# A change to a kernel

A Trainium2 kernel in raw Bass. Each change is traced through the code before it is run; then its result is given, and at the end why.

## The inputs

From the reference program:

~~~python
kernel_name = 'mk_flamingo_gated_d1_seqx_r4_973ce6'
~~~

The reference program's inputs, by name, type and shape:

~~~text
x: float32 [32, 256, 256]
ctx_1024: float32 [32, 256, 256]
g_xattn: float32 [1]
g_ffn: float32 [1]
L0_xattn_Wq: float32 [256, 256]
L0_xattn_bq: float32 [256]
L0_xattn_Wk: float32 [256, 256]
L0_xattn_bk: float32 [256]
L0_xattn_Wv: float32 [256, 256]
L0_xattn_bv: float32 [256]
L0_xattn_Wo: float32 [256, 256]
L0_xattn_bo: float32 [256]
L0_ffn_kernel: bfloat16 [256, 256]
L0_ffn_input_scale: float32 [1]
L0_ffn_kernel_scale: float32 [1]
L0_ffn_bias: bfloat16 [256]
~~~

## The kernel

This version passes the check below. Parts that the changes do not touch are left out, as marked.

~~~python
from contextlib import ExitStack
import concourse.bass as bass
from concourse import mybir
ALU = mybir.AluOpType
ACT = mybir.ActivationFunctionType
AX = mybir.AxisListType
BF16 = mybir.dt.bfloat16
F32 = mybir.dt.float32
I32 = mybir.dt.int32
P = 128
NB = 32
TOK = 256
E = 256
D = 16
NJ = E // D
EC = E // P
TT = TOK // P
TOPK = 64
GH = 8
GT = 2 * GH
RING = 4
OPS = 3
MASKS = 4
PARTS = 3
SPLITS = 96
EPS = 1e-5
BIG = 3.0e38
DROP = 2.0 ** 100
Q_LEVELS = (0, 0, 1, 1, 0, 2)
K_LEVELS = (0, 1, 0, 1, 2, 0)
ROUNDS = TOPK // 8
GUIDES = 3
AIM = 60.5
WINDOW = 8
START = 0.6745
SLOPE = 0.0115 / 2
ROOT_BITS = 532487669.0
NO_POINT = 1000.0
WIDE = ((0, 1, 2, 3), (6, 7, 8, 9), (12, 13, 14, 15))
NARROW = ((4, 5), (10, 11), ())
HEADS = ((0, 1, 2), (3, 4, 5), (6, 7))
QUARTER = 4
FINAL_BEFORE = (0, 14, 27)
FINAL = 45
MASK_LAG, MIX_LAG = 2, 4
def at(count):
    return max(count, 0) if isinstance(count, int) else count
def head_of(g, n):
    return 4 * (n % 4) + 2 * g + n // 4
def earlier(b, p, u, g, n, lag, before):
    if n >= lag:
        return b, p, u, g, n - lag
    if before:
        return (b, p, u, 0, n + GH - lag) if g else (b - 1, 1 - p, (u - 1) % OPS, 1, n + GH - lag)
    return None
def build(nc, x, ctx_in, g_x, g_f, Wq, bq, Wk, bk, Wv, bv, Wo, bo, fk, s_in, s_k, fb, out):
    with ExitStack() as stack:
        def sb(name, shape, dt=F32):
            return stack.enter_context(nc.sbuf_tensor(name, shape, dt))
        def ps(name, shape, dt=F32):
            return stack.enter_context(nc.psum_tensor(name, shape, dt))
        def sem(name):
            return stack.enter_context(nc.semaphore(name))
# ... lines 64 to 74 left out
        v_aug = [sb(f"v_aug{p}", [P, 2 * NJ, 2 * D]) for p in range(2)]
        score_sb = sb("score_sb", [P, RING, GT, TOK])
# ... lines 77 to 83 left out
        X = [sb(f"X{k}", [P, 2, GT]) for k in range(2)]
        A = [sb(f"A{k}", [P, 2, GT]) for k in range(2)]
        B = [sb(f"B{k}", [P, 2, GT]) for k in range(2)]
        AB = sb("AB", [P, 2, GT])
# ... lines 88 to 95 left out
        far = sb("far", [P, GT], I32)
        far_f = sb("far_f", [P, GT])
        both = sb("both", [P, GT], I32)
        act_junk = sb("act_junk", [P, GT, TOK], mybir.dt.int8)
        masked = sb("masked", [P, QUARTER, TOK])
        work = masked[:, 0:2, :]
        final_count = sb("final_count", [P, GT])
# ... lines 103 to 126 left out
        ones_r = sb("ones_r", [1, P])
        bv_row = sb("bv_row", [1, E])
        unfit = sb("unfit", [P, MASKS, 2, TOK], BF16)
        pT_sb = sb("pT_sb", [P, 2, 2 * TOK])
        o_sb = sb("o_sb", [P, NJ, 4 * D])
        attT = sb("attT", [P, EC, TOK])
        den_sb = sb("den_sb", [P, NJ * TOK // P])
# ... lines 134 to 170 left out
        ps_e = ps("ps_e", [P, 2, 512])
        ps_o = ps("ps_o", [P, 512])
        ps_a = ps("ps_a", [P, 512])
        ps_b = ps("ps_b", [P, 512])
# ... lines 175 to 203 left out
        s_thr = sem("thresholds_moved")
        s_cnt = sem("counted_by_scalar")
        s_fc = sem("final_counts_ready")
# ... lines 207 to 214 left out
        s_ge = sem("gauss_evacuated")
# ... lines 216 to 233 left out
        s_PT = sem("probs_ready")
# ... lines 235 to 238 left out
        s_PV = sem("values_mixed")
        s_O = sem("mixed_evacuated")
# ... lines 241 to 262 left out
        def carry(eng):
            eng.sem_inc(s_carrier, 1)
# ... lines 265 to 267 left out
        QK_MOVES = len(Q_LEVELS) * 16
        O_MOVES = (EC + 1) * 16
        V_MOVES = NJ * 16
        M_MOVES = 4 * PARTS * 16
        q_scr = nc.dram_tensor("q_scr", (3, E, TOK), BF16).ap()
        k_scr = nc.dram_tensor("k_scr", (3, E, TOK), BF16).ap()
        v_scr = nc.dram_tensor("v_scr", (TOK, E), F32).ap()
        o_scr = nc.dram_tensor("o_scr", (2 * D, NJ, TOK), F32).ap()
        r_scr = nc.dram_tensor("r_scr", (NJ, TOK), F32).ap()
        CONSTANTS = 34 + OPS
        def one_run(ap):
            return ap.rearrange("j (a k) -> (j a) k", k=NJ * TOK // P)
        def one(ap, b):
            return ap[bass.ds(b, 1)].rearrange("b p t e -> p (b t) e")
        def schedule(eng, batch):
            for b in range(4):
                batch(b, b % 2, b % OPS, lambda d, b=b: 0 <= b + d < NB)
            with eng.Fori(4, NB - 4, 2 * OPS) as start:
                i = nc.s_assert_within(start, 4, NB - 4 - 2 * OPS,
                                       skip_runtime_bounds_check_because="the loop's last start is one stride below its end")
                for k in range(2 * OPS):
                    batch(i + k, k % 2, (4 + k) % OPS, lambda d: True)
            for b in range(NB - 4, NB):
                batch(b, b % 2, b % OPS, lambda d, b=b: 0 <= b + d < NB)
# ... lines 292 to 390 left out
            def batch(b, p, u, has):
                if has(-2):
                    spread_reciprocals(b - 2)
                if has(3):
                    load_front(b + 3)
                move_maxima(b, u)
                if has(2):
                    move_operands(b + 2)
                if has(1):
                    move_values(b + 1, 1 - p)
                if has(-1):
                    move_out(b - 1)
                if has(-3):
                    store(b - 3, 1 - p)
                if has(-1):
                    sp.dma_start(x_res[1 - p][:], one(x_dram, b - 1)).then_inc(s_xr, 16)
# ... lines 407 to 551 left out
            def batch(b, p, u, has):
                gather_maxima(b, p)
                if has(-3):
                    round_tokens(b - 3, b + 2 if has(1) else NB)
                split_maxima(b)
                if has(-2):
                    normalise_attention(b - 2, p)
                if has(2):
                    split_operands(b + 2)
                    operands_by_head(b + 2, (u + 2) % OPS, 0)
                if has(-2):
                    second_layernorm(b - 2, p)
                if has(2):
                    operands_by_head(b + 2, (u + 2) % OPS, 1)
                if has(3):
                    front_layernorm(b + 3)
# ... lines 568 to 575 left out
        def _(pe):
# ... lines 577 to 586 left out
            def front_transposes(b, taken):
                pe.wait_ge(s_xn[0], b + 1)
                pe.wait_ge(s_mo, taken)
                pe.wait_ge(s_ctx, 16 * b + 16)
                pe.wait_ge(s_pv, at(b))
                pe.wait_ge(s_pe, at(2 * b))
                for dst, src in ((ps_a, xn_sb), (ps_b, ctx_sb)):
                    for c in range(EC):
                        for t in range(TT):
                            ins = nc.tensor.transpose(dst[:, c * TOK + t * P:c * TOK + t * P + P],
                                                      src[:, t, c * P:c * P + P], ident[:])
                ins.then_inc(s_ft, 1)
            def project(b, k, estimated):
                if k == 0:
                    pe.wait_ge(s_fe, 2 * b + 2)
                else:
                    pe.wait_ge(s_ge, estimated)
                dst, src = ((ps_a, xT), (ps_b, cT))[k]
                for oc in range(EC):
                    for ic in range(EC):
                        ins = nc.tensor.matmul(dst[:, oc * TOK:(oc + 1) * TOK], wT[k][:, ic, oc * P:oc * P + P],
                                               src[:, ic, :], start=(ic == 0), stop=(ic == EC - 1))
                ins.then_inc(s_fp, 1)
            def project_values(b):
                pe.wait_ge(s_pe, 2 * b + 1)
                for t in range(TT):
                    for ic in range(EC):
                        nc.tensor.matmul(ps_a[:, t * E:(t + 1) * E], cT[:, ic, t * P:(t + 1) * P], wT[2][:, ic, :],
                                         start=(ic == 0), stop=False)
                    ins = nc.tensor.matmul(ps_a[:, t * E:(t + 1) * E], ones_r[:], bv_row[:], start=False, stop=True)
                ins.then_inc(s_fv, 1)
            def key_moments(b):
                pe.wait_ge(s_ks, b + 1)
                pe.wait_ge(s_ge, at(2 * b - 2))
                for c in range(EC):
                    ins = nc.tensor.matmul(ps_mom, pick_dims[:], key_sums[:, :, c, :], start=(c == 0), stop=(c == EC - 1))
                ins.then_inc(s_mom, 1)
            def gauss(b, u, g, evacuated, projected):
                pe.wait_ge(s_W, b + 1)
                pe.wait_ge(s_fe, evacuated)
                pe.wait_ge(s_pe, projected)
                pe.wait_ge(s_ge, 2 * b + g)
                for n in range(GH):
                    h = head_of(g, n)
                    for jh in range(2):
                        t = 2 * n + jh
                        ins = nc.tensor.matmul(ps_b[:, (D + 1) * t:(D + 1) * (t + 1)],
                                               qs[u][0:D, h, 8 * jh:8 * jh + 8, :].rearrange("d j t -> d (j t)"),
                                               gauss_w[:, h, :], start=True, stop=True)
                ins.then_inc(s_gs, 1)
            def scores(b, u, g, n):
                H = 16 * b + GH * g + n
                h = head_of(g, n)
                if g == 0 and n == 0:
                    pe.wait_ge(s_qh, b + 1)
                    pe.wait_ge(s_kh, b + 1)
                pe.wait_ge(s_copied, at(H - 1))
                for jh in range(2):
                    ins = nc.tensor.matmul(ps_s[:, n % 2, jh * TOK:(jh + 1) * TOK],
                                           qs[u][0:SPLITS, h, 8 * jh:8 * jh + 8, :].rearrange("d j t -> d (j t)"),
                                           ks[u][0:SPLITS, h, :, :].rearrange("d j t -> d (j t)"), start=True, stop=True)
                ins.then_inc(s_S, 1)
            def exponents(b, p, u, g, n):
                H = 16 * b + GH * g + n
                h = head_of(g, n)
                if g == 0 and n == 0:
                    pe.wait_ge(s_mr, M_MOVES * (b + 1))
                pe.wait_ge(s_P, H + 1)
                pe.wait_ge(s_PT, at(H - 1))
                for kc in range(2):
                    nc.tensor.matmul(ps_e[:, n % 2, kc * TOK:(kc + 1) * TOK],
                                     ks[u][:, h, 8 * kc:8 * kc + 8, :].rearrange("d j t -> d (j t)"),
                                     qs[u][:, h, :, :].rearrange("d j t -> d (j t)"), start=True, stop=False)
                    for jh in range(2):
                        ins = nc.tensor.matmul(ps_e[:, n % 2, kc * TOK + jh * P:kc * TOK + jh * P + P],
                                               unfit[:, n % MASKS, jh, kc * P:kc * P + P], dropb[:], start=False, stop=(jh == 1))
                ins.then_inc(s_T, 1)
            def mix(b, p, u, g, n):
                H = 16 * b + GH * g + n
                c, half = n % 4, n // 4
                h = head_of(g, n)
                if g == 0 and n == 0:
                    pe.wait_ge(s_va, V_MOVES * (b + 1))
                pe.wait_ge(s_PT, H + 1)
                if c == 0:
                    pe.wait_ge(s_O, at(4 * b + 2 * g + half))
                for kc in range(2):
                    ins = nc.tensor.matmul(ps_o[32 * c:32 * c + 32, half * TOK:(half + 1) * TOK],
                                           v_aug[p][:, 2 * h + kc, :], pT_sb[:, n % 2, kc * TOK:(kc + 1) * TOK],
                                           start=(kc == 0), stop=(kc == 1), tile_position=(0, 32 * c))
                ins.then_inc(s_PV, 1)
            def out_project(b, sums):
                pe.wait_ge(s_norm, b + 1)
                pe.wait_ge(s_load, 2 * sums)
                pe.wait_ge(s_f, at(b))
                for t in range(TT):
                    for c in range(EC):
                        ins = nc.tensor.matmul(ps_x[:, t * E:(t + 1) * E], attT[:, c, t * P:t * P + P], wT[3][:, c, :],
                                               start=(c == 0), stop=(c == EC - 1))
                ins.then_inc(s_op, 1)
            def ffn_transposes(b, sums):
                pe.wait_ge(s_load, 2 * sums)
                pe.wait_ge(s_x1, b + 1)
                pe.wait_ge(s_q, b + 1)
                for c in range(EC):
                    for t in range(TT):
                        ins = nc.tensor.transpose(ps_xb[:, c * TOK + t * P:c * TOK + t * P + P],
                                                  xq_sb[:, t, c * P:c * P + P], identb[:])
                ins.then_inc(s_qt, 1)
            def ffn_matmul(b):
                pe.wait_ge(s_qe, b + 1)
                pe.wait_ge(s_kq, 1)
                for t in range(TT):
                    for c in range(EC):
                        ins = nc.tensor.matmul(ps_x[:, t * E:(t + 1) * E], xqT[:, c, t * P:t * P + P], kq_sb[:, c, :],
                                               start=(c == 0), stop=(c == EC - 1))
                ins.then_inc(s_fm, 1)
            def sum_unsure(i, updated, fed):
                pe.wait_ge(s_x1, at(updated))
                pe.wait_ge(s_f, at(fed))
                pe.wait_ge(s_flag, i + 1)
                nc.tensor.matmul(ps_x[0:1, 0:GT], ones_c[:], unsure_b[:], start=True, stop=True).then_inc(s_fsum, 1)
# ... lines 709 to 720 left out
                pe.wait_ge(s_mo, 1)
                gauss(0, 0, g, 4, 4)
            key_moments(1)
            scores(1, 1, 0, 0)
            def mix_stage(b, p, u, g, n, before):
                h = earlier(b, p, u, g, n, MASK_LAG, before)
                if h:
                    exponents(*h)
                h = earlier(b, p, u, g, n, MIX_LAG, before)
                if h:
                    mix(*h)
            def batch(b, p, u, has):
                for g in range(2):
                    mb, mp, mu, mg = (b - 1, 1 - p, (u - 1) % OPS, 1) if g == 0 else (b, p, u, 0)
                    mixes = g == 1 or has(-1)
                    if mixes:
                        sum_unsure(2 * mb + mg, b - 2, b - 2 if g else b - 3)
                    for n in range(GH):
                        if has(1) and (g, n) != (1, GH - 1):
                            scores(b + 1, (u + 1) % OPS, *divmod(GH * g + n + 1, GH))
                        if has(2) and (g, n) == (1, GH - 1):
                            scores(b + 2, (u + 2) % OPS, 0, 0)
                        if mixes:
                            mix_stage(mb, mp, mu, mg, n, has(-1))
                        if has(1) and (g, n) == (0, 0):
                            project_values(b + 1)
                        if has(2) and (g, n) == (0, 2):
                            front_transposes(b + 2, b + 2)
                        if has(2) and (g, n) == (0, 4):
                            project(b + 2, 0, 0)
                        if has(2) and (g, n) == (0, 6):
                            project(b + 2, 1, 2 * b + 3)
                        if has(-3) and (g, n) == (0, 3):
                            ffn_transposes(b - 3, 2 * b)
                        if has(-3) and (g, n) == (0, 5):
                            ffn_matmul(b - 3)
                        if has(-2) and (g, n) == (1, 2):
                            out_project(b - 2, 2 * b + 1)
                        if has(1) and n == 5:
                            gauss(b + 1, (u + 1) % OPS, g, 2 * b + 6 if has(2) else 2 * NB,
                                  2 * b + 4 + 2 * g if has(2) else 2 * NB)
                        if has(2) and (g, n) == (1, 7):
                            key_moments(b + 2)
            schedule(pe, batch)
            sum_unsure(2 * NB - 1, NB - 2, NB - 3)
            LAST = (NB - 1) % OPS
            for n in range(GH):
                mix_stage(NB - 1, 1, LAST, 1, n, True)
                if n == 3:
                    ffn_transposes(NB - 3, 2 * NB)
                if n == 5:
                    ffn_matmul(NB - 3)
                if n == 7:
                    out_project(NB - 2, 2 * NB)
            for n in range(GH - MASK_LAG, GH):
                exponents(NB - 1, 1, LAST, 1, n)
                mix(NB - 1, 1, LAST, 1, n - MASK_LAG)
            for n in range(GH - MASK_LAG, GH):
                mix(NB - 1, 1, LAST, 1, n)
            for b in (NB - 2, NB - 1):
                if b == NB - 1:
                    out_project(b, 2 * NB)
# ... lines 783 to 785 left out
        def _(act):
            for k in range(4):
                act.wait_ge(s_wps, k + 1)
                nc.scalar.copy(wT[k][:].rearrange("p c e -> p (c e)"), ps_a[:]).then_inc(s_wev, 1)
            act.wait_ge(s_small, 16 * 11)
            nc.scalar.activation(tg[:], gates[:], ACT.Tanh).then_inc(s_tanh, 1)
            def evacuate_front(b):
                act.wait_ge(s_ft, b + 1)
                act.wait_ge(s_fp, at(2 * b))
                act.wait_ge(s_fv, at(b))
                nc.scalar.copy(xT[:].rearrange("p c t -> p (c t)"), ps_a[:]).then_inc(s_fe, 1)
                nc.scalar.copy(cT[:].rearrange("p c t -> p (c t)"), ps_b[:]).then_inc(s_fe, 1)
            def evacuate_projection(b, k):
                act.wait_ge(s_fp, 2 * b + k + 1)
                act.wait_ge(s_sp, at(10 * (b - 1) + 5 + 5 * k))
                if k == 1:
                    act.wait_ge(s_ks, at(b))
                src = (ps_a, ps_b)[k]
                for c in range(EC):
                    ins = nc.scalar.activation(proj[k][:, c, :], src[:, c * TOK:(c + 1) * TOK], ACT.Identity,
                                               bias=b_col[:, k, c:c + 1], scale=(D ** -0.5 if k == 0 else 1.0))
                ins.then_inc(s_pe, 1)
            def evacuate_values(b):
                act.wait_ge(s_fv, b + 1)
                act.wait_ge(s_vd, at(16 * b))
                nc.scalar.copy(proj[2][:].rearrange("p t e -> p (t e)"), ps_a[:]).then_inc(s_pv, 1)
            def guide_counts(i, slot, r):
                act.wait_ge(s_cnt, at(GUIDES * i + r))
                act.wait_ge(s_fc, at(2 * (i - 1) + r))
                act.wait_ge(s_thr, GUIDES * i + r + 1)
                for t in range(GT):
                    ins = nc.scalar.activation(act_junk[:, t, :], score_sb[:, slot, t, :], ACT.Sign, scale=-1.0,
                                               bias=X[slot % 2][:, 0, t:t + 1], accum_out=count[slot % 2][:, t:t + 1])
                ins.then_inc(s_cnt, 1)
            def evacuate_moments(b):
                act.wait_ge(s_mom, b + 1)
                act.wait_ge(s_W, at(b))
                nc.scalar.copy(key_stats[:], ps_mom).then_inc(s_mo, 1)
            def evacuate_gauss(i):
                act.wait_ge(s_gs, i + 1)
                act.wait_ge(s_st, at(3 * i))
                act.wait_ge(s_fin, at(FINAL * (i - 2)))
                both = ps_b[:, 0:(D + 1) * GT].rearrange("p (t d) -> p t d", d=D + 1)
                nc.scalar.activation(gauss_sq, both[:, :, 0:D], ACT.Square)
                nc.scalar.copy(gauss_mean[:], both[:, :, D]).then_inc(s_ge, 1)
            def final_counts(i, slot, r, counted):
                act.wait_ge(s_fin, FINAL * i + 1)
                act.wait_ge(s_cnt, counted)
                for t in NARROW[r]:
                    ins = nc.scalar.activation(act_junk[:, t, :], score_sb[:, slot, t, :], ACT.Sign, scale=-1.0,
                                               bias=X[slot % 2][:, 0, t:t + 1], accum_out=final_count[:, t:t + 1])
                ins.then_inc(s_fc, 1)
            def masks_of(i, slot, n):
                H = GH * i + n
                act.wait_ge(s_sel, i + 1)
                act.wait_ge(s_T, at(H - MASKS + 1))
                for jh in range(2):
                    t = 2 * n + jh
                    ins = nc.scalar.activation(unfit[:, n % MASKS, jh, :], score_sb[:, slot, t, :], ACT.Relu, scale=-1.0,
                                               bias=thr[:, slot, t:t + 1])
                ins.then_inc(s_P, 1)
            def exps(i, n):
                H = GH * i + n
                act.wait_ge(s_T, H + 1)
                act.wait_ge(s_PV, at(H - 1))
                nc.scalar.activation(pT_sb[:, n % 2, :], ps_e[:, n % 2, :], ACT.Exp).then_inc(s_PT, 1)
            def evacuate_mixed(b, g, half):
                if g == 0 and half == 0:
                    act.wait_ge(s_Om, at(O_MOVES * b))
                act.wait_ge(s_PV, 16 * b + 8 * g + 4 * half + 4)
                q = 2 * g + half
                nc.scalar.copy(o_sb[:, :, D * q:D * q + D],
                               ps_o[:, half * TOK:(half + 1) * TOK].rearrange("p (j t) -> p j t", t=D)).then_inc(s_O, 1)
            def evacuate_quantised(b):
                act.wait_ge(s_qt, b + 1)
                act.wait_ge(s_fm, at(b))
                nc.scalar.copy(xqT[:].rearrange("p c t -> p (c t)"), ps_xb).then_inc(s_qe, 1)
            def evacuate_ffn(b):
                act.wait_ge(s_fm, b + 1)
                act.wait_ge(s_fb, at(b))
                nc.scalar.activation(f_sb[:].rearrange("p t e -> p (t e)"), ps_x[:], ACT.Copy, scale=oscl[:]).then_inc(s_f, 1)
            act.wait_ge(s_init, 3)
            act.wait_ge(s_id, CONSTANTS)
# ... lines 869 to 871 left out
                evacuate_projection(b, 1)
                if b == 0:
                    evacuate_values(0)
            def mixing(b, p, u, g, n, before):
                if n % 4 == 0 and before:
                    done = earlier(b, p, u, g, n, GH, before)
                    evacuate_mixed(done[0], done[3], n // 4)
                h = earlier(b, p, u, g, n, MIX_LAG, before)
                if h:
                    exps(2 * h[0] + h[3], h[4])
            def batch(b, p, u, has):
                for g in range(2):
                    mb, mp, mu, mg = (b - 1, 1 - p, (u - 1) % OPS, 1) if g == 0 else (b, p, u, 0)
                    mixes = g == 1 or has(-1)
                    guided = g == 0 or has(1)
                    for r in range(GUIDES):
                        if guided:
                            guide_counts(2 * b + g + 1, (2 * p + g + 1) % RING, r)
                        if NARROW[r]:
                            final_counts(2 * b + g, 2 * p + g, r, GUIDES * (2 * b + g + 1) + (r + 1 if guided else 0))
                        if has(1) and (g, r) == (0, 0):
                            evacuate_moments(b + 1)
                        if has(1) and r == GUIDES - 1:
                            evacuate_gauss(2 * (b + 1) + g)
                        for n in HEADS[r]:
                            if mixes:
                                masks_of(2 * mb + mg, 2 * mp + mg, n)
                                mixing(mb, mp, mu, mg, n, has(-1))
                            if has(1) and (g, n) == (0, 2):
                                evacuate_values(b + 1)
                            if has(2) and (g, n) == (0, 4):
                                evacuate_front(b + 2)
                            if has(2) and (g, n) == (0, 6):
                                evacuate_projection(b + 2, 0)
                            if has(2) and (g, n) == (1, 0):
                                evacuate_projection(b + 2, 1)
                            if has(-3) and (g, n) == (0, 5):
                                evacuate_quantised(b - 3)
                            if has(-3) and (g, n) == (0, 7):
                                evacuate_ffn(b - 3)
            evacuate_moments(0)
            for g in range(2):
                evacuate_gauss(g)
            for r in range(GUIDES):
                guide_counts(0, 0, r)
            schedule(act, batch)
            LAST = (NB - 1) % OPS
            for n in range(GH):
                masks_of(2 * NB - 1, RING - 1, n)
                mixing(NB - 1, 1, LAST, 1, n, True)
                if n == 5:
                    evacuate_quantised(NB - 3)
                if n == 7:
                    evacuate_ffn(NB - 3)
            evacuate_mixed(NB - 1, 1, 0)
            for n in range(GH - MIX_LAG, GH):
                exps(2 * NB - 1, n)
            evacuate_mixed(NB - 1, 1, 1)
            for b in (NB - 2, NB - 1):
                evacuate_quantised(b)
                evacuate_ffn(b)
        @block.vector
        def _(dve):
# ... lines 935 to 978 left out
            def copy_scores(i, slot, n, jh):
                H = GH * i + n
# ... lines 981 to 987 left out
            def sum_keys(b):
                dve.wait_ge(s_sq, b + 1)
                carry(dve)
                nc.vector.tensor_reduce(key_sums[:, 0], proj[1][:].rearrange("p c (h t) -> p c h t", t=D), AX.X, ALU.add)
                nc.vector.tensor_reduce(key_sums[:, 1], rest[:].rearrange("p c (h t) -> p c h t", t=D), AX.X,
                                        ALU.add).then_inc(s_ks, 1)
            def root(dst, src):
                return nc.vector.tensor_scalar(dst.bitcast(I32), src.bitcast(I32), 0.5, ROOT_BITS, ALU.mult, ALU.add)
            def weigh_keys(b):
                dve.wait_ge(s_mo, b + 1)
                carry(dve)
                dve.wait_ge(s_gs, at(2 * b))
                carry(dve)
                nc.vector.tensor_tensor(key_var[:], key_stats[:, 0:NJ], key_stats[:, 0:NJ], ALU.mult).then_inc(s_wd, 1)
                nc.vector.tensor_copy(gauss_w[:, :, D], key_stats[:, 0:NJ])
                dve.wait_ge(s_wd, 4 * b + 1)
                carry(dve)
                nc.vector.tensor_tensor(key_var[:], key_stats[:, NJ:2 * NJ], key_var[:], ALU.subtract).then_inc(s_wd, 1)
                dve.wait_ge(s_wd, 4 * b + 2)
                carry(dve)
                nc.vector.tensor_scalar(key_var[:], key_var[:], 0.0, None, ALU.max).then_inc(s_wd, 1)
                dve.wait_ge(s_wd, 4 * b + 3)
                carry(dve)
                root(key_var[:], key_var[:]).then_inc(s_wd, 1)
                dve.wait_ge(s_wd, 4 * b + 4)
                carry(dve)
                spreads = key_var[:].rearrange("d (h o) -> d h o", o=1).to_broadcast([D, NJ, D])
                unit_d = ident[0:D, 0:D].rearrange("d (o e) -> d o e", o=1).to_broadcast([D, NJ, D])
                nc.vector.tensor_tensor(gauss_w[:, :, 0:D], spreads, unit_d, ALU.mult).then_inc(s_W, 1)
            def start_thresholds(i, slot):
                x = X[slot % 2]
                sd = spread[slot % 2]
                dve.wait_ge(s_copied, GH * i + GH)
                carry(dve)
                dve.wait_ge(s_ge, i + 1)
                carry(dve)
                dve.wait_ge(s_thr, at(GUIDES * i))
                carry(dve)
                dve.wait_ge(s_fc, at(2 * (i - 1)))
                carry(dve)
                nc.vector.tensor_reduce(variance[:], gauss_sq, AX.X, ALU.add).then_inc(s_st, 1)
                nc.vector.memset(A[slot % 2][:], NO_POINT)
                nc.vector.memset(B[slot % 2][:], -NO_POINT)
                dve.wait_ge(s_st, 3 * i + 1)
                carry(dve)
                root(sd[:], variance[:]).then_inc(s_st, 1)
                dve.wait_ge(s_st, 3 * i + 2)
                carry(dve)
                nc.vector.scalar_tensor_tensor(x[:, 0, :], sd[:], START, gauss_mean[:], ALU.mult, ALU.add).then_inc(s_st, 1)
                dve.wait_ge(s_st, 3 * i + 3)
                carry(dve)
                dve.sem_inc(s_thr, 1)
            def update_thresholds(i, slot, r):
                x = X[slot % 2]
                lo_side, hi_side = A[slot % 2], B[slot % 2]
                off = x[:, 1:2, :].to_broadcast([P, 2, GT])
                dve.wait_ge(s_cnt, GUIDES * i + r + 1)
                carry(dve)
                nc.vector.tensor_tensor(x[:, 1, :], aim[:], count[slot % 2][:], ALU.subtract).then_inc(s_upd, 1)
                yield
# ... lines 1048 to 1092 left out
            def final_tiles(i, slot, r):
# ... lines 1094 to 1122 left out
                if narrow:
                    dve.wait_ge(s_fin, base + len(narrow))
                    carry(dve)
                    for k, t in enumerate(narrow):
                        nc.vector.max(following[:, t, 1:], masked[:, k, :]).then_inc(s_fin, 1)
            def final_thresholds(i, slot):
                base = FINAL * i + 36
                by_scalar = final_count[:, 4:].rearrange("p (a t) -> p a t", t=6)[:, :, 0:2]
                dve.wait_ge(s_fc, 2 * i + 2)
                carry(dve)
                dve.wait_ge(s_fin, base)
                carry(dve)
                nc.vector.tensor_scalar(by_scalar, by_scalar, -0.5, TOK / 2, ALU.mult, ALU.add).then_inc(s_fin, 1)
                nc.vector.tensor_tensor(s65[:], following[:, :, 1], following[:, :, 0], ALU.is_ge).then_inc(s_fin, 1)
                yield
                dve.wait_ge(s_fin, base + 2)
                carry(dve)
                nc.vector.scalar_tensor_tensor(s64[:], s65[:], 4.0 * TOK, final_count[:],
                                               ALU.mult, ALU.add).then_inc(s_fin, 1)
                counts = s64[:].rearrange("p (t o) -> p t o", o=1).to_broadcast([P, GT, WINDOW])
                places = ranks[:].rearrange("p (o r) -> p o r", o=1).to_broadcast([P, GT, WINDOW])
                yield
                dve.wait_ge(s_fin, base + 3)
                carry(dve)
                nc.vector.tensor_tensor(place[:], counts, places, ALU.is_equal).then_inc(s_fin, 1)
                yield
                dve.wait_ge(s_fin, base + 4)
                carry(dve)
                nc.vector.tensor_tensor(pick[:], place[:], following[:, :, 0:WINDOW], ALU.mult).then_inc(s_fin, 1)
                nc.vector.tensor_tensor(pick65[:], place[:], following[:, :, 1:1 + WINDOW], ALU.mult).then_inc(s_fin, 1)
                yield
                dve.wait_ge(s_fin, base + 6)
                carry(dve)
                nc.vector.tensor_reduce(s64[:], pick[:], AX.X, ALU.add).then_inc(s_fin, 1)
                nc.vector.tensor_reduce(s65[:], pick65[:], AX.X, ALU.add).then_inc(s_fin, 1)
                yield
                dve.wait_ge(s_fin, base + 8)
                carry(dve)
                nc.vector.tensor_copy(thr[:, slot, :], s64[:]).then_inc(s_fin, 1)
                nc.vector.scalar_tensor_tensor(unsure_b[:], s65[:], 0.0, s64[:], ALU.max, ALU.is_ge).then_inc(s_flag, 1)
# ... lines 1163 to 1277 left out
            def batch(b, p, u, has):
                for g in range(2):
# ... lines 1280 to 1286 left out
                    def copy(n, jh):
                        if has(1):
                            copy_scores(i + 2, fresh, n, jh)
                    for r in range(GUIDES):
# ... lines 1291 to 1304 left out
                            weigh_keys(b + 1)
                        if has(2) and (g, r) == (1, 2):
                            sum_keys(b + 2)
                        next(finals)
                        copy(HEADS[r][1], 0)
                        copy(HEADS[r][1], 1)
                        next(finals, None)
                        if last and has(1):
                            start_thresholds(i + 2, fresh)
                        steps = update_thresholds(i + 1, ahead, r) if guided else iter(())
                        ending = final_thresholds(i, slot) if last else iter(())
                        next(steps, None)
                        for jh in range(2):
                            next(ending, None)
                            next(steps, None)
                        for jh in range(2):
                            next(ending, None)
                            if not last:
                                copy(HEADS[r][2], jh)
                            next(steps, None)
                        for _ in ending:
                            next(steps, None)
                        for _ in steps:
# ... lines 1328 to 1355 left out
INS = ['x', 'ctx_1024', 'g_xattn', 'g_ffn', 'L0_xattn_Wq', 'L0_xattn_bq', 'L0_xattn_Wk', 'L0_xattn_bk', 'L0_xattn_Wv',
       'L0_xattn_bv', 'L0_xattn_Wo', 'L0_xattn_bo', 'L0_ffn_kernel', 'L0_ffn_input_scale', 'L0_ffn_kernel_scale',
       'L0_ffn_bias']
def kernel(**inputs):
# ... lines 1360 to 1365 left out
    for name in INS:
        a = _np.ascontiguousarray(inputs[name])
        arrays[f"in_{name}"] = a
        args.append(nc.dram_tensor(f"in_{name}", a.shape, _mybir.dt.from_np(a.dtype), kind="ExternalInput").ap())
    args.append(nc.dram_tensor("out_0", (NB, TOK, E), F32, kind="ExternalOutput").ap())
# ... lines 1371 to 1374 left out
~~~

## The check

Each version is built for the chip and then run in the instruction-level simulator with its race detector on. The run must end, and the outputs must be finite and agree with the reference within bounds. A version can fail by a data race, a semaphore race, a deadlock, NaN or inf, wrong values, a read of memory that it has not written, or a refusal by the build. The simulator fills memory that was never written with NaN and refuses most reads of bytes that still belong to an earlier tile. The race detector takes semaphore waits and drains, with what follows from them, as order. Queue order serves between TensorE's matmuls and transposes, except in the row-tile case below; on another engine it does not order a compute instruction's write after an earlier compute instruction's read, whatever the distance. It also counts as data races, when nothing orders them, two engines on one PSUM bank and 32-partition quadrant, reads included; two matmuls from different row tiles of one tiling mode into one bank and quadrant; and two Pool instructions in which different Q7 cores both read or both write the same 16 partitions, the cores being counted from each operand's start partition. A wait on an engine's compute instruction covers its earlier compute instructions. Most reads of SBUF or PSUM bytes last written under another tensor's name are refused, padding included.

## Change 1, to the kernel above

~~~diff
--- before.py
+++ after.py
@@ -42,7 +42,11 @@
 QUARTER = 4
 FINAL_BEFORE = (0, 14, 27)
 FINAL = 45
-MASK_LAG, MIX_LAG = 2, 4
+MIX_LAG = 3
+QUAD = 4
+PAIR = 2
+JUNK = 4
+THIRDS = ((0, 1, 2, 3, 4), (5, 6, 7, 8, 9), (10, 11, 12, 13, 14, 15))
 def at(count):
     return max(count, 0) if isinstance(count, int) else count
 def head_of(g, n):
@@ -96,7 +100,7 @@
         far = sb("far", [P, GT], I32)
         far_f = sb("far_f", [P, GT])
         both = sb("both", [P, GT], I32)
-        act_junk = sb("act_junk", [P, GT, TOK], mybir.dt.int8)
+        act_junk = sb("act_junk", [P, JUNK, TOK], mybir.dt.int8)
         masked = sb("masked", [P, QUARTER, TOK])
         work = masked[:, 0:2, :]
         final_count = sb("final_count", [P, GT])
@@ -127,7 +131,7 @@
         ones_r = sb("ones_r", [1, P])
         bv_row = sb("bv_row", [1, E])
         unfit = sb("unfit", [P, MASKS, 2, TOK], BF16)
-        pT_sb = sb("pT_sb", [P, 2, 2 * TOK])
+        pT_sb = sb("pT_sb", [P, QUAD, 2 * TOK])
         o_sb = sb("o_sb", [P, NJ, 4 * D])
         attT = sb("attT", [P, EC, TOK])
         den_sb = sb("den_sb", [P, NJ * TOK // P])
@@ -661,20 +665,22 @@
                         ins = nc.tensor.matmul(ps_e[:, n % 2, kc * TOK + jh * P:kc * TOK + jh * P + P],
                                                unfit[:, n % MASKS, jh, kc * P:kc * P + P], dropb[:], start=False, stop=(jh == 1))
                 ins.then_inc(s_T, 1)
-            def mix(b, p, u, g, n):
-                H = 16 * b + GH * g + n
-                c, half = n % 4, n // 4
-                h = head_of(g, n)
-                if g == 0 and n == 0:
+            def mix(b, p, u, g, pair):
+                H = 16 * b + GH * g + PAIR * pair
+                half = pair // 2
+                if g == 0 and pair == 0:
                     pe.wait_ge(s_va, V_MOVES * (b + 1))
-                pe.wait_ge(s_PT, H + 1)
-                if c == 0:
-                    pe.wait_ge(s_O, at(4 * b + 2 * g + half))
+                pe.wait_ge(s_PT, H + PAIR)
+                pe.wait_ge(s_O, at(4 * b + 2 * g + half))
                 for kc in range(2):
-                    ins = nc.tensor.matmul(ps_o[32 * c:32 * c + 32, half * TOK:(half + 1) * TOK],
-                                           v_aug[p][:, 2 * h + kc, :], pT_sb[:, n % 2, kc * TOK:(kc + 1) * TOK],
-                                           start=(kc == 0), stop=(kc == 1), tile_position=(0, 32 * c))
-                ins.then_inc(s_PV, 1)
+                    for k in range(PAIR):
+                        n = PAIR * pair + k
+                        c = n % QUAD
+                        ins = nc.tensor.matmul(ps_o[32 * c:32 * c + 32, half * TOK:(half + 1) * TOK],
+                                               v_aug[p][:, 2 * head_of(g, n) + kc, :],
+                                               pT_sb[:, c, kc * TOK:(kc + 1) * TOK],
+                                               start=(kc == 0), stop=(kc == 1), tile_position=(0, 32 * c))
+                ins.then_inc(s_PV, PAIR)
             def out_project(b, sums):
                 pe.wait_ge(s_norm, b + 1)
                 pe.wait_ge(s_load, 2 * sums)
@@ -721,62 +727,74 @@
                 pe.wait_ge(s_mo, 1)
                 gauss(0, 0, g, 4, 4)
             key_moments(1)
-            scores(1, 1, 0, 0)
-            def mix_stage(b, p, u, g, n, before):
-                h = earlier(b, p, u, g, n, MASK_LAG, before)
-                if h:
-                    exponents(*h)
-                h = earlier(b, p, u, g, n, MIX_LAG, before)
-                if h:
-                    mix(*h)
             def batch(b, p, u, has):
                 for g in range(2):
                     mb, mp, mu, mg = (b - 1, 1 - p, (u - 1) % OPS, 1) if g == 0 else (b, p, u, 0)
                     mixes = g == 1 or has(-1)
-                    if mixes:
-                        sum_unsure(2 * mb + mg, b - 2, b - 2 if g else b - 3)
-                    for n in range(GH):
-                        if has(1) and (g, n) != (1, GH - 1):
-                            scores(b + 1, (u + 1) % OPS, *divmod(GH * g + n + 1, GH))
-                        if has(2) and (g, n) == (1, GH - 1):
-                            scores(b + 2, (u + 2) % OPS, 0, 0)
-                        if mixes:
-                            mix_stage(mb, mp, mu, mg, n, has(-1))
-                        if has(1) and (g, n) == (0, 0):
-                            project_values(b + 1)
-                        if has(2) and (g, n) == (0, 2):
-                            front_transposes(b + 2, b + 2)
-                        if has(2) and (g, n) == (0, 4):
-                            project(b + 2, 0, 0)
-                        if has(2) and (g, n) == (0, 6):
-                            project(b + 2, 1, 2 * b + 3)
-                        if has(-3) and (g, n) == (0, 3):
-                            ffn_transposes(b - 3, 2 * b)
-                        if has(-3) and (g, n) == (0, 5):
-                            ffn_matmul(b - 3)
-                        if has(-2) and (g, n) == (1, 2):
-                            out_project(b - 2, 2 * b + 1)
-                        if has(1) and n == 5:
+                    def lagged(n):
+                        return earlier(mb, mp, mu, mg, n, MIX_LAG, has(-1)) if mixes else None
+                    def taken(n):
+                        if lagged(n):
+                            exponents(*lagged(n))
+                    def next_scores(n):
+                        if has(1):
+                            scores(b + 1, (u + 1) % OPS, g, n)
+                    for r in range(GUIDES):
+                        taken(HEADS[r][0])
+                        next_scores(HEADS[r][0])
+                        next_scores(HEADS[r][1])
+                        taken(HEADS[r][1])
+                        if has(1) and r == 2:
                             gauss(b + 1, (u + 1) % OPS, g, 2 * b + 6 if has(2) else 2 * NB,
                                   2 * b + 4 + 2 * g if has(2) else 2 * NB)
-                        if has(2) and (g, n) == (1, 7):
+                        if r == 0 and mixes:
+                            sum_unsure(2 * mb + mg, b - 2, b - 2 if g else b - 3)
+                        if r < 2:
+                            next_scores(HEADS[r][2])
+                            taken(HEADS[r][2])
+                        if has(1) and (g, r) == (0, 0):
+                            project_values(b + 1)
+                        if has(2) and (g, r) == (0, 1):
+                            front_transposes(b + 2, b + 2)
+                        if has(2) and (g, r) == (0, 2):
+                            project(b + 2, 0, 0)
+                        if has(2) and (g, r) == (1, 0):
+                            project(b + 2, 1, 2 * b + 3)
+                        if has(-2) and (g, r) == (1, 1):
+                            out_project(b - 2, 2 * b + 1)
+                        if has(2) and (g, r) == (1, 2):
                             key_moments(b + 2)
+                        if r == 0 and mixes and has(-1):
+                            mix(b - 1, 1 - p, (u - 1) % OPS, g, 2)
+                            mix(b - 1, 1 - p, (u - 1) % OPS, g, 3)
+                        if r == 1 and mixes:
+                            mix(mb, mp, mu, mg, 0)
+                        if r == 2 and mixes:
+                            mix(mb, mp, mu, mg, 1)
+                        if has(-3) and (g, r) == (0, 1):
+                            ffn_transposes(b - 3, 2 * b)
+                        if has(-3) and (g, r) == (0, 2):
+                            ffn_matmul(b - 3)
             schedule(pe, batch)
             sum_unsure(2 * NB - 1, NB - 2, NB - 3)
             LAST = (NB - 1) % OPS
-            for n in range(GH):
-                mix_stage(NB - 1, 1, LAST, 1, n, True)
+            for n in range(GH + MIX_LAG):
+                if n >= MIX_LAG:
+                    h = NB - 1, 1, LAST, 1, n - MIX_LAG
+                else:
+                    h = NB - 1, 1, LAST, 0, GH + n - MIX_LAG
+                exponents(*h)
+                if n == 2:
+                    mix(NB - 1, 1, LAST, 0, 2)
+                    mix(NB - 1, 1, LAST, 0, 3)
+                if n in (4, 6, 8, 10):
+                    mix(NB - 1, 1, LAST, 1, n // 2 - 2)
                 if n == 3:
                     ffn_transposes(NB - 3, 2 * NB)
                 if n == 5:
                     ffn_matmul(NB - 3)
                 if n == 7:
                     out_project(NB - 2, 2 * NB)
-            for n in range(GH - MASK_LAG, GH):
-                exponents(NB - 1, 1, LAST, 1, n)
-                mix(NB - 1, 1, LAST, 1, n - MASK_LAG)
-            for n in range(GH - MASK_LAG, GH):
-                mix(NB - 1, 1, LAST, 1, n)
             for b in (NB - 2, NB - 1):
                 if b == NB - 1:
                     out_project(b, 2 * NB)
@@ -809,14 +827,15 @@
                 act.wait_ge(s_fv, b + 1)
                 act.wait_ge(s_vd, at(16 * b))
                 nc.scalar.copy(proj[2][:].rearrange("p t e -> p (t e)"), ps_a[:]).then_inc(s_pv, 1)
-            def guide_counts(i, slot, r):
-                act.wait_ge(s_cnt, at(GUIDES * i + r))
-                act.wait_ge(s_fc, at(2 * (i - 1) + r))
-                act.wait_ge(s_thr, GUIDES * i + r + 1)
-                for t in range(GT):
-                    ins = nc.scalar.activation(act_junk[:, t, :], score_sb[:, slot, t, :], ACT.Sign, scale=-1.0,
+            def guide_counts(i, slot, r, tiles):
+                for t in tiles:
+                    if t == 0:
+                        act.wait_ge(s_thr, GUIDES * i + r + 1)
+                        act.wait_ge(s_fc, at(4 * (i - 1) + 2 * r))
+                    act.wait_ge(s_cnt, at(GT * (GUIDES * i + r) + t - JUNK + 1))
+                    ins = nc.scalar.activation(act_junk[:, t % JUNK, :], score_sb[:, slot, t, :], ACT.Sign, scale=-1.0,
                                                bias=X[slot % 2][:, 0, t:t + 1], accum_out=count[slot % 2][:, t:t + 1])
-                ins.then_inc(s_cnt, 1)
+                    ins.then_inc(s_cnt, 1)
             def evacuate_moments(b):
                 act.wait_ge(s_mom, b + 1)
                 act.wait_ge(s_W, at(b))
@@ -832,9 +851,9 @@
                 act.wait_ge(s_fin, FINAL * i + 1)
                 act.wait_ge(s_cnt, counted)
                 for t in NARROW[r]:
-                    ins = nc.scalar.activation(act_junk[:, t, :], score_sb[:, slot, t, :], ACT.Sign, scale=-1.0,
+                    ins = nc.scalar.activation(act_junk[:, t % JUNK, :], score_sb[:, slot, t, :], ACT.Sign, scale=-1.0,
                                                bias=X[slot % 2][:, 0, t:t + 1], accum_out=final_count[:, t:t + 1])
-                ins.then_inc(s_fc, 1)
+                    ins.then_inc(s_fc, 1)
             def masks_of(i, slot, n):
                 H = GH * i + n
                 act.wait_ge(s_sel, i + 1)
@@ -847,8 +866,8 @@
             def exps(i, n):
                 H = GH * i + n
                 act.wait_ge(s_T, H + 1)
-                act.wait_ge(s_PV, at(H - 1))
-                nc.scalar.activation(pT_sb[:, n % 2, :], ps_e[:, n % 2, :], ACT.Exp).then_inc(s_PT, 1)
+                act.wait_ge(s_PV, at(H - QUAD + 1))
+                nc.scalar.activation(pT_sb[:, n % QUAD, :], ps_e[:, n % 2, :], ACT.Exp).then_inc(s_PT, 1)
             def evacuate_mixed(b, g, half):
                 if g == 0 and half == 0:
                     act.wait_ge(s_Om, at(O_MOVES * b))
@@ -872,60 +891,64 @@
                 evacuate_projection(b, 1)
                 if b == 0:
                     evacuate_values(0)
-            def mixing(b, p, u, g, n, before):
-                if n % 4 == 0 and before:
-                    done = earlier(b, p, u, g, n, GH, before)
-                    evacuate_mixed(done[0], done[3], n // 4)
-                h = earlier(b, p, u, g, n, MIX_LAG, before)
-                if h:
-                    exps(2 * h[0] + h[3], h[4])
             def batch(b, p, u, has):
                 for g in range(2):
                     mb, mp, mu, mg = (b - 1, 1 - p, (u - 1) % OPS, 1) if g == 0 else (b, p, u, 0)
                     mixes = g == 1 or has(-1)
                     guided = g == 0 or has(1)
+                    def taken(n):
+                        h = earlier(mb, mp, mu, mg, n, MIX_LAG, has(-1)) if mixes else None
+                        if h:
+                            exps(2 * h[0] + h[3], h[4])
                     for r in range(GUIDES):
-                        if guided:
-                            guide_counts(2 * b + g + 1, (2 * p + g + 1) % RING, r)
-                        if NARROW[r]:
-                            final_counts(2 * b + g, 2 * p + g, r, GUIDES * (2 * b + g + 1) + (r + 1 if guided else 0))
+                        for k in range(3):
+                            if k < len(HEADS[r]):
+                                taken(HEADS[r][k])
+                            elif has(1):
+                                evacuate_gauss(2 * (b + 1) + g)
+                            if guided:
+                                guide_counts(2 * b + g + 1, (2 * p + g + 1) % RING, r, THIRDS[k])
                         if has(1) and (g, r) == (0, 0):
                             evacuate_moments(b + 1)
-                        if has(1) and r == GUIDES - 1:
-                            evacuate_gauss(2 * (b + 1) + g)
-                        for n in HEADS[r]:
-                            if mixes:
+                        if r < 2 and mixes and has(-1):
+                            evacuate_mixed(b - 1, g, r)
+                        if NARROW[r]:
+                            final_counts(2 * b + g, 2 * p + g, r, GT * (GUIDES * (2 * b + g + 1) + (r + 1 if guided else 0)))
+                        if mixes:
+                            for n in HEADS[r]:
                                 masks_of(2 * mb + mg, 2 * mp + mg, n)
-                                mixing(mb, mp, mu, mg, n, has(-1))
-                            if has(1) and (g, n) == (0, 2):
-                                evacuate_values(b + 1)
-                            if has(2) and (g, n) == (0, 4):
-                                evacuate_front(b + 2)
-                            if has(2) and (g, n) == (0, 6):
-                                evacuate_projection(b + 2, 0)
-                            if has(2) and (g, n) == (1, 0):
-                                evacuate_projection(b + 2, 1)
-                            if has(-3) and (g, n) == (0, 5):
-                                evacuate_quantised(b - 3)
-                            if has(-3) and (g, n) == (0, 7):
-                                evacuate_ffn(b - 3)
+                        if has(1) and (g, r) == (0, 0):
+                            evacuate_values(b + 1)
+                        if has(2) and (g, r) == (0, 1):
+                            evacuate_front(b + 2)
+                        if has(2) and (g, r) == (0, 2):
+                            evacuate_projection(b + 2, 0)
+                        if has(2) and (g, r) == (1, 0):
+                            evacuate_projection(b + 2, 1)
+                        if has(-3) and (g, r) == (0, 1):
+                            evacuate_quantised(b - 3)
+                        if has(-3) and (g, r) == (0, 2):
+                            evacuate_ffn(b - 3)
             evacuate_moments(0)
             for g in range(2):
                 evacuate_gauss(g)
             for r in range(GUIDES):
-                guide_counts(0, 0, r)
+                guide_counts(0, 0, r, range(GT))
             schedule(act, batch)
-            LAST = (NB - 1) % OPS
-            for n in range(GH):
-                masks_of(2 * NB - 1, RING - 1, n)
-                mixing(NB - 1, 1, LAST, 1, n, True)
+            for n in range(GH + MIX_LAG):
+                if n < GH:
+                    masks_of(2 * NB - 1, RING - 1, n)
+                exps(2 * NB - 1 if n >= MIX_LAG else 2 * NB - 2, (n - MIX_LAG) % GH)
+                if n == 0:
+                    evacuate_mixed(NB - 1, 0, 0)
+                if n == 3:
+                    evacuate_mixed(NB - 1, 0, 1)
+                if n == 7:
+                    evacuate_mixed(NB - 1, 1, 0)
                 if n == 5:
                     evacuate_quantised(NB - 3)
                 if n == 7:
                     evacuate_ffn(NB - 3)
-            evacuate_mixed(NB - 1, 1, 0)
-            for n in range(GH - MIX_LAG, GH):
-                exps(2 * NB - 1, n)
             evacuate_mixed(NB - 1, 1, 1)
             for b in (NB - 2, NB - 1):
                 evacuate_quantised(b)
@@ -1023,7 +1046,7 @@
                 carry(dve)
                 dve.wait_ge(s_thr, at(GUIDES * i))
                 carry(dve)
-                dve.wait_ge(s_fc, at(2 * (i - 1)))
+                dve.wait_ge(s_fc, at(4 * (i - 1)))
                 carry(dve)
                 nc.vector.tensor_reduce(variance[:], gauss_sq, AX.X, ALU.add).then_inc(s_st, 1)
                 nc.vector.memset(A[slot % 2][:], NO_POINT)
@@ -1041,7 +1064,7 @@
                 x = X[slot % 2]
                 lo_side, hi_side = A[slot % 2], B[slot % 2]
                 off = x[:, 1:2, :].to_broadcast([P, 2, GT])
-                dve.wait_ge(s_cnt, GUIDES * i + r + 1)
+                dve.wait_ge(s_cnt, GT * (GUIDES * i + r + 1))
                 carry(dve)
                 nc.vector.tensor_tensor(x[:, 1, :], aim[:], count[slot % 2][:], ALU.subtract).then_inc(s_upd, 1)
                 yield
@@ -1128,7 +1151,7 @@
             def final_thresholds(i, slot):
                 base = FINAL * i + 36
                 by_scalar = final_count[:, 4:].rearrange("p (a t) -> p a t", t=6)[:, :, 0:2]
-                dve.wait_ge(s_fc, 2 * i + 2)
+                dve.wait_ge(s_fc, 4 * i + 4)
                 carry(dve)
                 dve.wait_ge(s_fin, base)
                 carry(dve)
@@ -1305,23 +1328,18 @@
                             weigh_keys(b + 1)
                         if has(2) and (g, r) == (1, 2):
                             sum_keys(b + 2)
-                        next(finals)
                         copy(HEADS[r][1], 0)
                         copy(HEADS[r][1], 1)
+                        next(finals)
+                        if not last:
+                            copy(HEADS[r][2], 0)
+                            copy(HEADS[r][2], 1)
                         next(finals, None)
                         if last and has(1):
                             start_thresholds(i + 2, fresh)
                         steps = update_thresholds(i + 1, ahead, r) if guided else iter(())
                         ending = final_thresholds(i, slot) if last else iter(())
                         next(steps, None)
-                        for jh in range(2):
-                            next(ending, None)
-                            next(steps, None)
-                        for jh in range(2):
-                            next(ending, None)
-                            if not last:
-                                copy(HEADS[r][2], jh)
-                            next(steps, None)
                         for _ in ending:
                             next(steps, None)
                         for _ in steps:
~~~

### Trace

1. Hunks in order.
 - Constants: `MASK_LAG` goes, `MIX_LAG = 3`, and `QUAD`, `PAIR`, `JUNK`, `THIRDS` arrive.
 - `act_junk` shrinks to 4 slots and `pT_sb` grows to 4 slots (4 KiB more, about 3 KiB saved in junk).
 - `mix` handles a pair of heads: `ps_o`, `s_PT`, `s_O`, `s_PV` by 2.
 - PE `batch` and tail: new order of scores, exponents, gauss, projections, `key_moments`, mixes, ffn.
 - ACT `guide_counts` and `final_counts`: one increment per tile on `s_cnt` and `s_fc`.
 - `exps` uses slot `n % QUAD`. ACT `batch` and tail are reordered.
 - DVE: waits on `s_fc` and `s_cnt` are scaled, and copies are moved.

2. Counting semaphores. Guide tile t of round N waits for `GT*N + t - 3`, so the writer of slot t%4 four tiles back is done. At r=0,1,2 of i the `s_fc` waits are 4(i-1), +2, +4. Finals of i-1 give 2 in round 0 and 2 in round 1, each before the next guide. `final_thresholds` waits 4i+4, matching four tiles per i. `update_thresholds` waits 16 per round. Final tiles use slots 0,1 and then 2,3 after a full `s_cnt`. These close.

3. Mask ring. Heads 3, 4, 5 are masked at the end of ACT r=1. Head 5 needs `s_T` at H-3, local value 2. PE r=1 issues exponents 0, 1, 2 from masks made in r=0. Round 2 masks 6 and 7 need 3 and 4, while exponents 3 and 4 are issued at `taken(6)` and `taken(7)`. Closed by `pe.wait_ge(s_P, H + 1)` against masks made one round earlier.

4. Probability ring. `exps` of head 4 waits for local `s_PV` 1. Pair 0 is issued at the end of PE r=1 and gives 2. Head 7 needs 4, and pair 1 at the end of r=2 gives 4. Head 0 of the next group needs 5; pairs 2 and 3 come at the end of r=0. No cycle here.

5. `ps_o`. Pair 0 waits `s_O` 4b+2g, so the previous group's half 1 must be out. ACT does that in r=1 after exps 0..2, which PE's r=1 exponents feed before the mix. Pair 2 waits for half 0, evacuated in ACT r=0. Is a half written while the other is read in the same bank? No: the count covers every earlier evacuation. The pair writes different column tiles with a full 128-row contraction, so no row tiles differ.

6. Which group do the carried mixes name? At loop g=0 the masks are for (b-1,1) and heads 5..7 come from (b-1,0); `mix(b-1, ..., g, 2)` names g=0. At g=1 they come from (b-1,1). Correct. At b=0 they are skipped by `has(-1)`.

7. Tail. n=0..2 take heads 5, 6, 7 of (31,0), then mix pairs 2 and 3. n=4 mixes pair 0 after exps 0 and 1, with half 1 evacuated at ACT n=3. n=10 mixes pair 3 after head 7. Masks at n=7 need four exponents, done by n=6. It ends.

8. Front work. `front_transposes(b+2)` waits `s_mo` b+2 and `s_pv` b+2, both from ACT (0,0). ACT's moments copy comes after `evacuate_gauss` of the previous (1,2), so that read of `ps_b` is covered. `project(b+2, 1)` at (1,0) waits `s_ge` 2b+3, the evacuation of `gauss(b+1, g=0)`. `gauss` g=1 waits `s_pe` 2b+6. Good.

9. Now PE (1,2): `gauss(b+1, ..)` is issued, then `key_moments(b+2)`, then `mix(mb, mp, mu, mg, 1)`. What does `key_moments` wait for? `s_ks` at b+3 and `s_ge` at 2(b+2)-2 = 2b+2. The evacuation of `gauss(b+1, g=1)` is i=2b+3 and brings `s_ge` to 2b+4. So `key_moments` does not wait for it. ACT reads `ps_b[:, 0:(D+1)*GT]` across all partitions.

10. Where is `ps_mom`? Its definition is left out. The tensors `ps_e`, `ps_o`, `ps_a` and `ps_b` are printed; `ps_s` and `ps_x` are seen in use. With two banks each for `ps_e` and `ps_s`, all eight are used, so `ps_mom` aliases one. The writer that waits on `s_mo` is `front_transposes`, into `ps_a` and `ps_b`. The prologue also waits `s_mo` 1 right before `gauss(0, ...)`, which writes only `ps_b`. In `ps_a` the first-batch `project_values(1)` would overwrite it with no visible wait on `s_mo`. `gauss` takes columns 0..271 of 512, leaving room. `ps_b` is the strong reading, not a printed fact.

11. Did the old order protect this? Old PE (1,5) issued gauss, and at n=7 `mix_stage` ran before `key_moments`. Its `mix` of head 3 waited `s_PT` local 4. ACT did exps(3) at n=7, after `evacuate_gauss` at the start of r=2. So the gauss read was finished through `s_PT`.

12. New order at b=1, g=1, r=2. PE before `key_moments`: exponents(3) needs `s_PT` local 2, exponents(4) needs 3, which is exps(2) from ACT r=1. Scores 7 needs copies. None reaches ACT's k=2 step `evacuate_gauss(5)`. The mix that waits local `s_PT` 4 now follows `key_moments`, and exps(3) itself now precedes `evacuate_gauss` (k=0 against k=2).

13. Can `s_ks` order it? `sum_keys(b+2)` waits `s_sq` and runs on DVE at (1,2), ahead of `start_thresholds(i+2)`, the visible DVE wait on that `s_ge`. The producer of `s_sq` is left out; its input `proj[1]` was evacuated in (1,0), so nothing printed ties it to the (1,2) evacuation.

14. So a TensorE write to partitions 0..15 of `ps_b` and ScalarE's gauss read have no order. The Trainium skill's PSUM page says two engines on one bank and 32-partition quadrant collide even at disjoint columns. Queue order covers gauss before `key_moments`, not ACT's read.

15. Weighing. Counts, rings and tail close, with no deadlock seen. The leading fault is `key_moments` losing the indirect wait through `mix`, first met at b=0, g=1, r=2. The remaining doubt is the hidden alias of `ps_mom` and the hidden chain behind `s_sq`. The forecast is a data race on the PSUM bank.

Verdict before the run: it fails with a data race (chance of passing: 25 in 100).

### Result

The version failed with a data race.

~~~text
PsumBankConflict: PSUM bank conflict (core 0): PE WRITE(ps_b) and the earlier Activation READ(ps_b) both use PSUM bank 6, partitions 0-31, and nothing orders them: the earlier instruction is Activation instruction #198 and engine PE is only synchronized with Activation instructions through #182.
Prior Instruction I-9467 : ACT TensorCopy out=[dt.float32@gauss_mean_set:[[16, 128], [1, 16]]] in=[dt.float32@ps_b_set+16:[[512, 128], [17, 16]]]  update:S[gauss_evacuated]++1
Current Instruction I-4231 :  PE Matmult wait:S[gauss_evacuated]>=2 out=[dt.float32@ps_b_set:[[512, 16], [1, 32]]] in=[dt.float32@key_sums_set:[[64, 128], [32, 2], [1, 16]], dt.float32@pick_dims_set:[[16, 128], [1, 16]]] start_tensor_calc=True stop_tensor_calc=False tile_size=(128, 32) tile_position=(0, 0) 
~~~

## Trying a fix

Step 9 found this fault. PE's `wait:S[gauss_evacuated]>=2` is `key_moments(2)`; Activation #198 is likely `evacuate_gauss(3)`, which raises the count to 4, beyond the PE's coverage through #182. The wait must name 2b, the last preceding gauss evacuation.

~~~diff
--- before.py
+++ after.py
@@ -622,5 +622,5 @@
             def key_moments(b):
                 pe.wait_ge(s_ks, b + 1)
-                pe.wait_ge(s_ge, at(2 * b - 2))
+                pe.wait_ge(s_ge, at(2 * b))
                 for c in range(EC):
                     ins = nc.tensor.matmul(ps_mom, pick_dims[:], key_sums[:, :, c, :], start=(c == 0), stop=(c == EC - 1))
~~~

`key_moments(b+2)` now waits for 2b+4, reached by `evacuate_gauss(2b+3)`, so the bank 6 read ends before the write. ACT needs only `exponents` of heads 3 and 4, pair 0 and the gauss before it, all issued earlier on PE, so no cycle appears. In the prologue `key_moments(1)` waits for 2, reached once thresholds of group 0 start; that relies on left-out code. A fault hidden by the early stop is the larger risk. Chance of passing: 77 in 100.

The patched version passed the check.

The run confirms the added order; the patched version was not run on a chip. The patch cures the fault and gives up the overlap of the moments matmul with that evacuation. The forecast's "ACT needs only" is false: ACT also waits for `s_thr`, `s_st` and `s_fin` from DVE. Its prologue claim rests on left-out lines. No other printed place needs the same mend.

## Why change 1 failed

The Trainium skill's PSUM page gives the deciding rule: two engines on one bank and 32-partition quadrant need order, and TensorE's queue does not order ScalarE's read. Before the change, `key_moments` followed the `mix` of head 3, whose `s_PT` wait covered an `exps` issued after `evacuate_gauss`. A chip would be harmed if the accesses met, by a collision or by moments overwriting unread gauss values (not run).

The trace in hindsight. The trace's forecast was right, and by the true cause. Steps 9, 11 and 12 decided it.

Step 10 counts the gauss columns rightly (0..271), but its hint in "leaving room", that the moments lie outside them, is false: the message puts the moments output at columns 0 to 31 of `ps_b`, inside the gauss columns. So more is at stake than the disjoint-column collision that step 14 leans on; column 16 is both written and read.

Step 10's placing of `ps_mom` rested on left-out lines, and step 13 left the producer of `s_sq` open. The failing run settles both: the tensor is `ps_b`, and no left-out chain orders the evacuation before the write. The patched version shows that the longer wait brings no deadlock and that no second fault was hidden behind the first.

To carry over. When instructions on either side of a shared PSUM bank are reordered, compute the semaphore value that the last evacuation of that bank brings. Check that the next writer waits for it itself, or through a wait that still precedes the writer and whose increment still follows the evacuation.
